# A change to a kernel

A Trainium2 kernel in raw Bass. Each change is traced through the code before it is run; then its result is given, and at the end why.

## The inputs

From the reference program:

~~~python
kernel_name = 'mk_gnn_resnorm_d4_gnn_r64_3a9c32'
~~~

The reference program's inputs, by name, type and shape:

~~~text
x: float32 [100000, 32]
src: int32 [25000]
dst: int32 [25000]
edge_type_86: int32 [25000]
edge_weight: float32 [25000]
L1_gnn_w: float32 [4, 32, 32]
L1_gnn_fc_w: float32 [1, 64]
L1_gnn_fc_b: float32 [1]
L1_gnn_bias: float32 [32]
L2_gnn_weight: float32 [16, 32, 32]
L2_gnn_w_comp: float32 [86, 16]
L2_gnn_self_loop_weight: float32 [32, 32]
L2_gnn_A1_w: float32 [32, 32]
L2_gnn_A1_b: float32 [32]
L2_gnn_A2_w: float32 [32, 32]
L2_gnn_A2_b: float32 [32]
L2_gnn_rel_emb: float32 [86, 32]
~~~

## The kernel

This version passes the check below. Parts that the changes do not touch are left out, as marked.

~~~python
from contextlib import ExitStack, contextmanager
import concourse.bass as bass
from concourse import mybir
ALU = mybir.AluOpType
ACT = mybir.ActivationFunctionType
AX = mybir.AxisListType
F32 = mybir.dt.float32
F16 = mybir.dt.float16
BF16 = mybir.dt.bfloat16
I32 = mybir.dt.int32
P = 128
BIG = 1.0e30
EPS = 1e-5
class Steps:
    def __init__(self, eng, sem, trips=None):
        self.eng, self.sem, self.n, self.off, self.trips, self.dyn = eng, sem, 0, None, trips, 0
    def plus(self, a, b):
        return b if a is None else a + b
    def do(self, ins):
        ins.then_inc(self.sem, 1)
        self.n += 1
    def wait(self, behind=0):
        v = self.off
        if self.dyn:
            v = self.plus(v, self.trips * self.dyn)
        self.eng.wait_ge(self.sem, self.plus(v, self.n - behind))
    def seq(self, ins):
        self.do(ins)
        self.wait()
# ... lines 30 to 47 left out
def gnn_resnorm(nc, x, src, dst, etype, eweight, w1, fc_w, fc_b, bias1, w2, w_comp, w_self, A1w, A1b, A2w, A2b,
                rel_emb, out):
    N, D = x.shape
    E = src.shape[0]
    T = -(-E // P)
    EP = P * T
# ... lines 54 to 57 left out
    NB_COL = 256
    NA_CH = -(-(N + 1) // (NB_COL * P))
    HB_COL = 784
    HH = HB_COL // 2
    HA_CH = -(-(N + 1) // (HB_COL * P))
    NT_ROWS = HA_CH * P * HB_COL
    CU = 4
# ... lines 65 to 78 stand in the diff
    OOB = 2 * N
    NODE_P = 125
    NROWS = N // NODE_P
    CH = 20
    CR = NROWS // CH
    GT = 4
    NG = T // GT
    assert K_STEPS - 4 == ROUNDS - 1 and T % (2 * U) == 0 and T % GT == 0 and D == 32 and NROWS % CH == 0 and NG % 2 == 1
    ctx = ExitStack()
    with ctx:
# ... lines 89 to 95 stand in the diff
        list_d = [nc.dram_tensor("sums_by_list0", (ZROW + 1, TW), F32).ap(),
                  nc.dram_tensor("sums_by_list1", (ZROW + 1, D), F32).ap()]
        pay_d = nc.dram_tensor("payload", (ZROW + 1, 4), F32).ap()
# ... lines 99 to 106 stand in the diff
        RB = sb("RB", [P, T * RW])
# ... lines 108 to 117 stand in the diff
        e_f = lambda name: sb(name, [P, T], F32)
        srci, dsti, etyi = e_i("srci"), e_i("dsti"), e_i("etyi")
# ... lines 120 to 126 stand in the diff
        xsi, xdi = e_i("xsi"), e_i("xdi")
        act0 = e_f("act0")
        osi, odi = xsi, etyi
        c1, c2, c3, ginf = e_f("c1"), e_f("c2"), e_f("c3"), b_s
        t1w = sb("t1w", [P, CW])[:, :]
        vq = wide_f("posf")
        posf = vq[:, 0:T]
        qi, ti = sb("qi", [P, LW], I32), sb("ti", [P, LW], I32)
        dmask, dfirst, dend = e_f("dmask"), e_f("dfirst"), e_f("dend")
        t1c, t2c, t3 = wide_f("t1"), wide_f("t2"), e_f("t3")
        t1, t2 = t1c[:, 0:T], t2c[:, 0:T]
        iota_h = sb("iota_h", [P, NA_CH * P], F16)
        ident = sb("ident", [P, P])
# ... lines 140 to 211 left out
        bdy, bdm = sb("bdy", [P, GT * D]), sb("bdm", [P, GT * D])
# ... lines 213 to 224 left out
        xt = sb("xt", [P, 2, P])
# ... lines 226 to 228 left out
        xg = sb("xg", [P, 2, P])
# ... lines 230 to 232 left out
        car = sb("car", [P, D])
        tl = sb("tl", [P, D])
        RC = 2 * U
# ... lines 236 to 239 left out
        nxs = (sb("nx", [P, CR * D])[:, :], YW[:, at + GT * P:at + GT * P + CR * D])
        assert at + GT * P + CR * D <= CW * D
# ... lines 242 to 247 stand in the diff
        s_in = sem("edges_loaded")
        s_w = sem("weights_loaded")
        s_bd = sem("basis_weights_loaded")
        s_zr = sem("zero_row_set")
        s_ztab = sem("zero_rows_written")
        s_const = sem("pool_constants_ready")
# ... lines 254 to 259 left out
        s_tick = [sem(f"tick_{e}") for e in ("pool", "act", "dve", "pe", "sp")]
# ... lines 261 to 280 left out
        s_tail = sem("tails_ready")
        s_carry = sem("carries_ready")
        s_tab = sem("table_tile_ready")
        s_tabw = sem("table_written")
# ... lines 285 to 295 left out
        s_x1, s_x1w = sem("x1_ready"), [sem(f"x1_{side}_written") for side in ("dst", "src")]
        s_srt = [sem(f"sorted_{side}_staged") for side in ("dst", "src")]
        s_sget = [[sem(f"sorted_{side}_landed{h}") for h in range(2)] for side in ("dst", "src")]
        s_gw = sem("single_attention_written")
        s_sort, s_dup = sem("sorted_steps"), sem("repeated_attention_ready")
# ... lines 301 to 307 stand in the diff
        s_wb = sem("blocks_built")
        s_ei = sem("exponentials_wanted")
# ... lines 310 to 318 left out
        s_fst, s_fget = sem("list_rows_staged"), [sem(f"list_rows_landed{h}") for h in range(2)]
# ... lines 320 to 340 left out
        s_rmm = sem("relation_rows_ready")
        s_rcp = sem("relation_rows_copied")
# ... lines 343 to 349 stand in the diff
        dense = lambda a, w: a[0:EP, :].rearrange("(p t) d -> p (t d)", t=T)
        PASS_OUT_DST = 0
# ... lines 352 to 359 left out
        def list_dma(pool, v, n, a, b, w, table, scatter=False):
            with pool.Fori(0, n) as i:
                for h in range(2):
                    pool.wait_ge(s_lslot[v], i * 2 + (list_slot_count(a, b, n) + h))
                    pool.sem_inc(s_tick[0], 1)
                    for j in range(CU):
                        off = bass.IndirectOffsetOnAxis(ap=cidx[:, h, j:j + 1], axis=0)
                        row = cring[:, h, j * w:(j + 1) * w]
# ... lines 368 to 410 left out
        def _(sp):
# ... lines 412 to 416 left out
            sp.dma_start(relf[0:NR, NB:RW], rel_emb).then_inc(s_w, 16)
# ... lines 418 to 428 left out
            sp.dma_start(b_fcb[:, :], fc_b.partition_broadcast(P)).then_inc(s_w, 16)
            for j in range(4):
# ... lines 431 to 444 stand in the diff
                flat = tab[0:ZROW, :].rearrange("(p j) w -> p (j w)", p=P)
                width = CW * tab.shape[1]
                for at_ in range(0, width, width // 2):
                    sp.dma_start(flat[:, at_:at_ + width // 2], RB[:, 0:width // 2]).then_inc(s_expzw, 16)
# ... lines 449 to 455 left out
            def node_store(c, b=0):
                sp.wait_ge(s_nok, c + 1)
                sp.sem_inc(s_tick[4], 1)
                sp.dma_start(node_rows(out, c), nxs[b][0:NODE_P, :]).then_inc(s_nout, 16)
            def node_stored(c):
                sp.wait_ge(s_nout, c * 16 + 16)
                sp.sem_inc(s_tick[4], 1)
# ... lines 463 to 469 left out
            with sp.Fori(0, CH // 2 - 1) as m:
                for b in range(2):
# ... lines 472 to 481 stand in the diff
            def write_list(v, n, tile, w, k=0):
                sp.wait_ge(s_ltab[v], k + 1)
                sp.sem_inc(s_tick[4], 1)
# ... lines 485 to 489 left out
            n0 = sp.value_load(trips_i[0][0:1, 0:1], min_val=1, max_val=CW // (2 * CU))
# ... lines 491 to 495 left out
            write_list(1, n1, SW, D)
            with sp.Fori(0, K_STEPS - 4) as k:
# ... lines 498 to 504 stand in the diff
                sp.wait_ge(s_pput[h], nd * (16 * CU))
                sp.sem_inc(s_tick[4], 1)
# ... lines 507 to 514 stand in the diff
            for h in range(2):
                sp.wait_ge(s_tput[h], ns * (16 * CU))
# ... lines 517 to 528 stand in the diff
            pool.memset(ones[:, :], 1.0).then_inc(s_const, 1)
            pool.memset(up[:, :], 1.0).then_inc(s_const, 1)
            pool.memset(low[:, :], 1.0).then_inc(s_const, 1)
            pool.iota(iota_h[:, :], pattern=[[1, NA_CH * P]], base=0, channel_multiplier=0,
                      allow_small_or_imprecise_dtypes=True).then_inc(s_const, 1)
            pool.wait_ge(s_const, 5)
            pool.affine_select(out=ident[:, :], in_=ident[:, :], compare_op=ALU.not_equal, fill=1.0, base=0,
                               pattern=[[-1, P]], channel_multiplier=1).then_inc(s_const, 1)
            pool.affine_select(out=up[:, :], in_=up[:, :], compare_op=ALU.is_gt, fill=0.0, base=0,
                               pattern=[[1, P]], channel_multiplier=-1).then_inc(s_const, 1)
            pool.affine_select(out=low[:, :], in_=low[:, :], compare_op=ALU.is_gt, fill=0.0, base=0,
                               pattern=[[-1, P]], channel_multiplier=1).then_inc(s_const, 1)
            pool.iota(iota_w, pattern=[[1, HB_COL]], base=0, channel_multiplier=0,
                      allow_small_or_imprecise_dtypes=True).then_inc(s_const, 1)
            pool.iota(ramp_c[:, :], pattern=[[-1, LW]], base=CW, channel_multiplier=0,
                      allow_small_or_imprecise_dtypes=True).then_inc(s_const, 1)
            pool.iota(pb[:, 0:1], pattern=[[1, 1]], base=0, channel_multiplier=CW,
                      allow_small_or_imprecise_dtypes=True).then_inc(s_const, 1)
            pool.iota(pneg[:, :], pattern=[[1, 1]], base=0, channel_multiplier=-1,
                      allow_small_or_imprecise_dtypes=True).then_inc(s_const, 1)
            pool.iota(pb[:, 1:2], pattern=[[1, 1]], base=CW, channel_multiplier=T,
                      allow_small_or_imprecise_dtypes=True).then_inc(s_const, 1)
            pool.wait_ge(s_ids, 1)
            gather_edges(pool, x[:, :], xsi, XS, D, s_xs)
# ... lines 553 to 559 stand in the diff
            pool.wait_ge(s_fullw, 16)
            list_dma(pool, 0, n0, 0, 0, TW, full_d[:, :])
# ... lines 562 to 565 left out
            pool.wait_ge(s_ltabw[0], n0 * 16)
            pool.sem_inc(s_tick[0], 1)
            def fetch_rows(n, idx, table, dest, staged_s, landed_s, k=0):
                width = 2 * CU * D
                get0, step0 = (n * (16 * CU), n * 4) if k else (0, 0)
                def take(h, at_, landed):
                    pool.wait_ge(landed_s[h], landed)
                    pool.sem_inc(s_tick[0], 1)
                    pool.tensor_copy(out=dest[:, bass.ds(at_, CU * D)], in_=ring[:, h, 0:CU * D]).then_inc(staged_s, 1)
                def issue(h, i, staged):
                    pool.tensor_copy(out=aidx[:, h, 0:CU], in_=idx[:, bass.ds(i * (2 * CU) + h * CU, CU)]
                                     ).then_inc(staged_s, 1)
                    pool.wait_ge(staged_s, staged)
                    pool.sem_inc(s_tick[0], 1)
                    for j in range(CU):
                        pool.indirect_dma_start(out=ring_row(h, j, D), out_offset=None, in_=table,
                                                in_offset=bass.IndirectOffsetOnAxis(ap=aidx[:, h, j:j + 1], axis=0)
                                                ).then_inc(landed_s[h], 16)
                plus = lambda a, b: a + b if k else b
                for h in range(2):
                    issue(h, 0, plus(step0, h + 1))
                with pool.Fori(1, n) as i:
                    for h in range(2):
                        take(h, i * width + (h * CU * D - width), plus(get0, i * (16 * CU)))
                        issue(h, i, plus(step0, i * 4 + 2 * h))
                for h in range(2):
                    take(h, n * width + (h * CU * D - width), n * (16 * CU * (k + 1)))
# ... lines 593 to 609 left out
            def put_rest(trip, first, n, put_s):
                with pool.Fori(first, n) as i:
                    trip(i)
                for h in range(2):
                    pool.wait_ge(put_s[h], n * (16 * CU))
                    pool.sem_inc(s_tick[0], 1)
# ... lines 616 to 625 left out
            for k in range(K_STEPS - 3):
                pool.wait_ge(s_ltabw[1], n1 * (16 * (k + 1)))
                pool.sem_inc(s_tick[0], 1)
                list_dma(pool, 1, n1, k + 2, k + 2, D, list_d[1][:, :])
                if k + 1 < STEP_PUTS:
# ... lines 631 to 649 stand in the diff
                        pool.wait_ge(s_aput[h], i * (16 * CU))
                        pool.sem_inc(s_tick[0], 1)
# ... lines 652 to 654 left out
                    pool.sem_inc(s_tick[0], 1)
# ... lines 656 to 659 left out
                for h in range(2):
                    pool.wait_ge(s_aget[h], i * (16 * CU) + 16 * CU)
                    pool.sem_inc(s_tick[0], 1)
                    for j in range(CU):
                        pool.indirect_dma_start(out=attd_d[:, :], out_offset=bass.IndirectOffsetOnAxis(
                            ap=aidx[:, h, CU + j:CU + j + 1], axis=0), in_=ring_row(h, j, D), in_offset=None,
                            bounds_check=EP - 1, oob_is_err=False).then_inc(s_aput[h], 16)
# ... lines 667 to 670 left out
            for h in range(2):
                pool.wait_ge(s_aput[h], m0 * (16 * CU))
                pool.sem_inc(s_tick[0], 1)
# ... lines 674 to 676 left out
            for h in range(2):
                pool.wait_ge(s_aput[h], n0 * (16 * CU))
                pool.sem_inc(s_tick[0], 1)
            put_rows(ns, qi, SA, D, att_d[:, :], s_dset, s_dput, EP - 1)
            def out_src_slot(n, b):
                pool.wait_ge(s_oslot, n + 1)
                pool.sem_inc(s_tick[0], 1)
# ... lines 684 to 687 left out
            pool.wait_ge(s_nout, 16 * CH)
# ... lines 689 to 695 stand in the diff
            pool.indirect_dma_start(out=out[:, :], out_offset=bass.IndirectOffsetOnAxis(ap=cidx[:, 0, 0:1], axis=0),
# ... lines 697 to 699 left out
            for b in range(2):
                pool.wait_ge(s_oland[b], 16 * U * ROUNDS)
            for h in range(2):
                pool.wait_ge(s_land[h], land_count(PASS_OUT_DST, ROUNDS - 1))
        def bc3(ap, n):
            return ap.unsqueeze(2).to_broadcast([ap.shape[0], ap.shape[1], n])
# ... lines 706 to 708 left out
        def _(dve):
# ... lines 710 to 969 left out
            def expand(t3_, bits=range(7, -1, -1)):
# ... lines 971 to 978 stand in the diff
            dve.wait_ge(s_nout, 16 * CH)
# ... lines 980 to 1002 left out
            nd, ns = (dve.value_load(trips_i[v][0:1, 0:1], min_val=1, max_val=CW // (2 * CU)) for v in (2, 3))
# ... lines 1004 to 1029 left out
            pos, row = lkey[:, 0:CW], lval[:, 0:CW]
# ... lines 1031 to 1037 left out
                                          op1=ALU.mult))
            st.do(V.tensor_scalar(drow[:, 0:T], row[:, 0:T], float(OOB), None, ALU.add))
# ... lines 1040 to 1045 stand in the diff
            expand(posf[:, :].unsqueeze(2))
            st.seq(V.scalar_tensor_tensor(out=posf[:, :], in0=posf[:, :], scalar=-1.0, in1=t1[:, :], op0=ALU.add,
# ... lines 1048 to 1067 left out
            def carries():
                dve.sem_inc(s_tail, 1)
# ... lines 1070 to 1077 stand in the diff
                if enter:
# ... lines 1079 to 1092 stand in the diff
                st.do(V.tensor_scalar(t2[:, :], t2[:, :], t1[:, T - 1:T], None, ALU.mult))
                st.wait()
# ... lines 1095 to 1103 stand in the diff
                st.do(V.tensor_scalar(ends[:, 0:T - 1], mask[:, 1:T], -1.0, 1.0, ALU.mult, ALU.add))
                st.do(V.tensor_reduce(tm[:, :], fcar[:, :], AX.X, ALU.max))
# ... lines 1106 to 1118 left out
            def chunk(t, i, w=D):
                return t[:, bass.ds(i * (RC * w), RC * w)].rearrange("p (t d) -> p t d", d=w)
            cols2 = lambda t, i: t[:, bass.ds(i * RC, RC)]
            def norm_chunk(tiles, i, sq_area=None):
# ... lines 1123 to 1143 left out
                for m, t in enumerate(tiles):
                    st.do(V.tensor_tensor(chunk(t, i), chunk(t, i), bc3(part(roots, m), D), ALU.mult))
                st.wait()
# ... lines 1147 to 1153 stand in the diff
                    st.seq(V.tensor_reduce(mean, chunk(t, i), AX.X, ALU.add))
                    st.seq(V.scalar_tensor_tensor(out=chunk(t, i), in0=bc3(mean, D), scalar=-1.0 / D, in1=chunk(t, i),
                                                  op0=ALU.mult, op1=ALU.add))
                    dve.sem_inc(s_sqw, 1)
                def variance(i):
                    dve.wait_ge(s_sqr, sq0 + i + 1)
                    st.seq(V.tensor_reduce(halves_[i % 2], areas[i % 2].rearrange("p (t d) -> p t d", d=D), AX.X, ALU.add))
                    dve.sem_inc(s_rtw, 1)
                def scale(i):
                    dve.wait_ge(s_rtr, rt0 + i + 1)
                    st.seq(V.reciprocal(inv, halves_[i % 2]))
                    st.do(V.tensor_tensor(chunk(t, i), chunk(t, i), bc3(inv, D), ALU.mult))
                    if both:
                        st.seq(V.reciprocal(all_roots[i % 2], all_roots[i % 2]))
                        st.do(V.tensor_tensor(cols2(rr, i), all_roots[i % 2], halves_[i % 2], ALU.mult))
                    st.wait()
                    last_ops(i)
                for i in range(ROUNDS + 2):
                    if i < ROUNDS:
                        center(i)
                    if i >= 2:
                        scale(i - 2)
                    if 1 <= i <= ROUNDS:
                        variance(i - 1)
# ... lines 1178 to 1184 stand in the diff
                st.do(V.memset(lkey, 0.0))
                st.do(V.memset(lval, 0.0))
# ... lines 1187 to 1460 left out
            for i in range(3, ROUNDS):
                first_parts(i)
# ... lines 1463 to 1485 stand in the diff
                out=chunk(XD, i), in0=chunk(XD, i), scalar=1 + ALPHA, in1=chunk(S, i), op0=ALU.mult, op1=ALU.add)), none)
            dve.sem_inc(s_x1, 1)
            i4 = e4w[:, :].rearrange("p (j w) -> p j w", w=4)
# ... lines 1489 to 1495 left out
            st.do(V.tensor_scalar(qi[:, 0:CW], t1c[:, :], float(ZROW), None, ALU.add))
            st.do(V.memset(ti[:, CW:LW], OOB))
# ... lines 1498 to 1508 stand in the diff
                dve.sem_inc(tick, 1)
# ... lines 1510 to 1573 left out
            def add_first(scale):
                with sg.trip_loop(2) as i:
                    e = sq_p[:, 0:2 * CU * D].rearrange("p (t d) -> p t d", d=D)
                    rows = SA[:, bass.ds(i * (2 * CU * D), 2 * CU * D)].rearrange("p (t d) -> p t d", d=D)
# ... lines 1578 to 1580 left out
                    sg.seq(V.tensor_tensor(rows, rows, e, ALU.add))
                    dve.sem_inc(tick, 1)
# ... lines 1583 to 1588 stand in the diff
                st.seq(V.tensor_scalar(hi, chunk(XS, i), 0.0, None, ALU.add))
                st.seq(V.tensor_tensor(lo, chunk(XS, i), hi, ALU.subtract))
# ... lines 1591 to 1654 left out
            dve.wait_ge(s_rcp, NG + 1)
            with st.loop(ROUNDS, 1 + 13 * RG) as i:
                relation_groups(i)
            dve.wait_ge(s_self, NG + 2)
# ... lines 1659 to 1664 left out
            st.seq(V.tensor_tensor(S[:, :], S[:, :], Y[:, :], ALU.add))
            st.seq(V.tensor_scalar(S[:, :], S[:, :], 0.0, None, ALU.max))
# ... lines 1667 to 1673 stand in the diff
                norm_chunk((XD,), i, sq_area=sq_s)
            held, row, rowsq, heldx = c3, y4[:, 0, :], y4[:, 1, :], cidx[:, 0, 0:1]
# ... lines 1676 to 1678 left out
            st.seq(V.tensor_reduce(tm[:, :], t2[:, :], AX.X, ALU.add))
# ... lines 1680 to 1686 stand in the diff
                    return V.tensor_scalar(ridx[:, h, :], cols(idx, i, h), 0.0, None, ALU.add)
                return fill
            def out_dst(i):
# ... lines 1690 to 1696 left out
                if not isinstance(i, int):
                    last = S[:, bass.ds(i * (RC * D) - D, D)]
# ... lines 1699 to 1724 left out
        def _(act):
            A = nc.scalar
# ... lines 1727 to 1764 left out
            def norm_acts(t, areas, between=None, both=False):
                sq0, rt0 = nsquare[0], nroot[0]
                for i in range(ROUNDS + 1):
                    if i < ROUNDS:
                        act.wait_ge(s_sqw, sq0 + i + 1)
                        A.activation(areas[i % 2], t[:, i * RC * D:(i + 1) * RC * D], ACT.Square).then_inc(s_sqr, 1)
                    if i:
                        half = roots[:, ((i - 1) % 2) * RC:((i - 1) % 2 + 1) * RC]
                        act.wait_ge(s_rtw, rt0 + i)
                        if both:
                            A.activation(all_roots[(i - 1) % 2], half, ACT.Sqrt, scale=ROOTS["all"][0] / D,
                                         bias=eps_t["all"][:, 0:1])
                        A.activation(half, half, ACT.Sqrt, scale=ROOTS["norm"][0] / D,
                                     bias=eps_t["norm"][:, 0:1]).then_inc(s_rtr, 1)
                        if between:
                            between(i - 1)
                nsquare[0] += ROUNDS
                nroot[0] += ROUNDS
            def copy_transposed(i, b):
                act.wait_ge(s_ohT, i + 1)
                act.sem_inc(tick, 1)
                for k in range(2):
                    last = A.activation(ohaT[b][:, 2 * k:2 * k + 2, :].rearrange("p j n -> p (j n)"),
# ... lines 1788 to 1792 left out
            with act.Fori(0, nd) as k:
                for b in range(2):
# ... lines 1795 to 1797 left out
                    for m in range(2):
                        last = A.activation(rhi[1 - b][:, 2 * m:2 * m + 2, :].rearrange("p c n -> p (c n)"),
                                            bank[m][:, :], ACT.Copy)
                    last.then_inc(s_rhi, 1)
# ... lines 1802 to 1804 left out
            A.activation(t2[:, :], t2[:, :], ACT.Sqrt).then_inc(s_sro, 1)
# ... lines 1806 to 1808 left out
            n0 = act.value_load(trips_i[0][0:1, 0:1], min_val=1, max_val=CW // (2 * CU))
            act.wait_ge(s_ltabw[0], n0 * 16)
            act.sem_inc(tick, 1)
            A.activation(RB[:, 0:T * D], YW[:, 0:T * D], ACT.Copy).then_inc(s_val0, 1)
# ... lines 1813 to 1843 stand in the diff
                act.sem_inc(tick, 1)
# ... lines 1845 to 1848 left out
                A.activation(xg[:, j % 2, :].rearrange("p (t d) -> p t d", d=D), edges_g(t3_, g),
                             ACT.Copy).then_inc(s_stg[k], 1)
            act.wait_ge(s_ei, 1)
            A.activation(z4w[:, :], z4w[:, :], ACT.Exp).then_inc(s_eo, 1)
            act.wait_ge(s_trips[3], 1)
            ns = act.value_load(trips_i[3][0:1, 0:1], min_val=1, max_val=CW // (2 * CU))
# ... lines 1855 to 1916 left out
        def _(pe):
# ... lines 1918 to 1962 left out
            def rank_counts(i, b):
# ... lines 1964 to 1973 left out
                for j in range(4):
                    g = bank[5 + j // 2][:, (j % 2) * NB_COL:(j % 2 + 1) * NB_COL]
                    for c in range(NA_CH):
                        for m, part in enumerate((rhi, rlo)):
                            last = M.matmul(g, ohaT[b][:, j, c * P:(c + 1) * P], part[b][:, c, :],
# ... lines 1979 to 2011 left out
            with pe.Fori(0, K_STEPS - 4) as k:
                pe.wait_ge(s_tail, k + (n_carry + 1))
                pe.sem_inc(tick, 1)
                M.matmul(bank[7][:, 0:D], dcar[:, :], tl[:, :], start=True, stop=True).then_inc(s_carry, 1)
            n_carry += K_STEPS - 4
            carry(dcar, D)
# ... lines 2018 to 2039 stand in the diff
                last = M.transpose(bank[4][:, h * P:(h + 1) * P], tl[:, h:h + 1].to_broadcast([P, P]), ident[:, :])
            last.then_inc(s_tr, 1)
# ... lines 2042 to 2045 left out
            ns = pe.value_load(trips_i[3][0:1, 0:1], min_val=1, max_val=CW // (2 * CU))
            pe.sem_inc(s_dxtp, 2)
            pe.sem_inc(s_dhp, 2)
            with pe.Fori(0, ns) as k:
                for b in range(2):
# ... lines 2051 to 2053 left out
                    M.transpose(bank[b][:, 0:P], xg[:, b, :], ident[:, :]).then_inc(s_dxtp, 1)
# ... lines 2055 to 2060 left out
            def relation_row(g):
                pe.wait_ge(s_rcp, g + 1)
                pe.sem_inc(tick, 1)
                for c in range(GT):
                    last = M.transpose(bank[0][:, 0:256].bitcast(F16)[:, c * P:(c + 1) * P],
# ... lines 2066 to 2069 left out
                for c in range(GT):
                    for k in range(3):
                        last = M.matmul(bank[1][:, c * RW:(c + 1) * RW], ohr[:, c * P:(c + 1) * P], rel3[:, k, :],
# ... lines 2073 to 2134 left out
~~~

## The check

Each version is built for the chip and then run in the instruction-level simulator with its race detector on. The run must end, and the outputs must be finite and agree with the reference within bounds. A version can fail by a data race, a semaphore race, a deadlock, NaN or inf, wrong values, a read of memory that it has not written, or a refusal by the build. The simulator fills memory that was never written with NaN and refuses most reads of bytes that still belong to an earlier tile. The race detector takes semaphore waits and drains, with what follows from them, as order. Queue order serves between TensorE's matmuls and transposes, except in the row-tile case below; on another engine it does not order a compute instruction's write after an earlier compute instruction's read, whatever the distance. It also counts as data races, when nothing orders them, two engines on one PSUM bank and 32-partition quadrant, reads included; two matmuls from different row tiles of one tiling mode into one bank and quadrant; and two Pool instructions in which different Q7 cores both read or both write the same 16 partitions, the cores being counted from each operand's start partition. A wait on an engine's compute instruction covers its earlier compute instructions. Most reads of SBUF or PSUM bytes last written under another tensor's name are refused, padding included.

## Change 1, to the kernel above

~~~diff
--- before.py
+++ after.py
@@ -65,14 +65,14 @@
     CW = 200
     LW = CW + 2 * CU
     TW = D + 4
-    ZERO_DMAS = 13
+    ZERO_DMAS = 11
     ZROW = P * CW
     U = 14
     ROUNDS = T // (2 * U)
     LAND = 16 * U
     RW = 48
     MAGIC = 12582912.0
-    PAIRS = 17
+    SINGLES = 13
     STEP_PUTS = 6
     K_STEPS = 10
     ALPHA = 0.1
@@ -89,7 +89,6 @@
         sb = lambda name, shape, dt=F32: ctx.enter_context(nc.sbuf_tensor(name, shape, dt))
         sem = lambda name: ctx.enter_context(nc.semaphore(name))
         nt_d = nc.dram_tensor("node_table", (NT_ROWS, 4), F32).ap()
-        agg_d = nc.dram_tensor("appnp_table", (ZROW + 1, D), F32).ap()
         att_d = nc.dram_tensor("attention_table", (ZROW + 1, D), F32).ap()
         rgcn_d = nc.dram_tensor("rgcn_table", (ZROW + 1, D), F32).ap()
         full_d = nc.dram_tensor("sums_by_edge", (ZROW + 1, TW), F32).ap()
@@ -99,8 +98,9 @@
         exp_d = nc.dram_tensor("list1_values_by_edge", (EP, D), F32).ap()
         attd_d = nc.dram_tensor("attention_by_edge", (EP, D), F32).ap()
         inv_d = nc.dram_tensor("repeated_edges_by_src", (P * CW, 4), F32).ap()
-        x1_d = [nc.dram_tensor(f"x1_{side}_by_edge", (ZROW + 1, D), F32).ap() for side in ("dst", "src")]
+        x1_d = nc.dram_tensor("x1_by_edge", (ZROW + 1 + EP, D), F32).ap()
         bank = [ctx.enter_context(nc.psum_tensor(f"bank{i}", [P, 512], F32)) for i in range(8)]
+        pmask, pfirst, pend = bank[3][:, 0:256], bank[3][:, 256:512], bank[2][:, 0:256]
         XS = sb("XS", [P, T * D])
         XD, YW, SW = sb("XD", [P, T * D]), sb("YW", [P, CW * D]), sb("SW", [P, CW * D])
         Y, S = YW[:, 0:T * D], SW[:, 0:T * D]
@@ -108,10 +108,12 @@
         RC0 = 2 * U
         v3 = lambda t, w=D: t.rearrange("p (t d) -> p t d", d=w)
         XS3, XD3, Y3, S3 = v3(XS[:, :]), v3(XD[:, :]), v3(Y[:, :]), v3(S[:, :])
-        SRD, SRS = RB[:, 0:CW * D], SW[:, 0:CW * D]
+        SRD, SRS = RB[:, 0:CW * D], YW[:, 0:CW * D]
         SA = YW[:, 0:CW * D]
         sq_n = [RB[:, CW * D + b * RC0 * D:CW * D + (b + 1) * RC0 * D] for b in range(2)]
-        assert CW * D + 2 * RC0 * D <= T * RW
+        XT0 = CW * D + 2 * RC0 * D
+        xt4 = [RB[:, XT0 + b * 512:XT0 + (b + 1) * 512] for b in range(2)]
+        assert XT0 + 2 * 512 <= T * RW
         ring = sb("ring", [P, 2, U * D])
         ridx = sb("ridx", [P, 2, U], I32)
         e_i = lambda name: sb(name, [P, T], I32)
@@ -120,7 +122,7 @@
         ew = e_f("ew")
         srcf, dstf = e_f("srcf"), e_f("dstf")
         rows0 = sb("rows0", [P, LW], I32)
-        tmpi, moved, bitw = rows0[:, 0:T], dsti, srci
+        tmpi, moved = rows0[:, 0:T], dsti
         wide_f = lambda name: sb(name, [P, CW])
         smask, sfirst, send, ks = wide_f("a_s"), wide_f("b_s"), wide_f("a_d"), wide_f("b_d")
         a_s, b_s, a_d, b_d = (t[:, 0:T] for t in (smask, sfirst, send, ks))
@@ -242,6 +244,7 @@
         nr1 = roots[:, 0:CR]
         nsq3 = v3(nsq)
         dupay, drow = nxs[0][:, 0:CW * 4], nxs[0][:, CW * 4:CW * 4 + LW].bitcast(I32)
+        si = drow
         assert CW * 4 + LW <= CR * D
         sq_p = prods[:, :, :].rearrange("p a b -> p (a b)")
         s_pad = sem("padding_set")
@@ -301,7 +304,8 @@
         s_dset, s_dput = sem("repeated_attention_staged"), [sem(f"repeated_attention_written{h}") for h in range(2)]
         s_tset, s_tput = sem("repeated_targets_staged"), [sem(f"repeated_targets_written{h}") for h in range(2)]
         s_al = sem("attention_loaded")
-        s_sstg, s_sxtp, s_sxtc = sem("single_staged"), sem("single_transposed"), sem("single_copied")
+        s_sxtp, s_sxtc = sem("single_transposed"), sem("single_copied")
+        s_listed = sem("listed_x1_rows_merged")
         s_shp, s_sgo = sem("single_products_ready"), sem("single_products_copied")
         s_dstg, s_dxtp, s_dxtc = sem("sorted_group_staged"), sem("sorted_group_transposed"), sem("sorted_group_copied")
         s_dhp, s_dhpu = sem("head_products_ready"), sem("head_products_used")
@@ -343,7 +347,8 @@
         s_msg, s_msgu = sem("basis_products_ready"), sem("basis_products_used")
         NODE_STEPS = 14
         ROWS_AHEAD = 4
-        assert CH % 2 == 0 and NG == 2 * (PAIRS + ROUNDS) + 1 == 7 * ROUNDS
+        assert CH % 2 == 0 and NG == 7 * ROUNDS == 4 * (SINGLES - 1) + 1 and SINGLES <= 2 * ROUNDS
+        single_groups = [range(4 * k, min(4 * k + 4, NG)) for k in range(SINGLES)]
         block = ctx.enter_context(nc.Block())
         edges = lambda a: a[0:(P - 1) * T].rearrange("(p t) -> p t", t=T)
         edges_last = lambda a: a[(P - 1) * T:E].rearrange("(p t) -> p t", p=1)
@@ -431,14 +436,14 @@
                 sp.dma_start(wf[32 * j:32 * j + 32, :].rearrange("i (b o) -> i b o", b=NB),
                              w2.rearrange("b i o -> i b o")).then_inc(s_bd, 16)
             sp.wait_ge(s_zr, 1)
-            for tab in (agg_d, att_d, rgcn_d, full_d, *list_d, *x1_d):
+            for tab in (att_d, rgcn_d, full_d, *list_d, x1_d):
                 sp.dma_start(tab[ZROW:ZROW + 1, :], zrow[0:1, 0:tab.shape[1]]).then_inc(s_ztab, 16)
             sp.dma_start(pay_d[ZROW:ZROW + 1, :], zrow4[:, :]).then_inc(s_ztab, 16)
             sp.wait_ge(s_expz, 1)
             sp.dma_start(inv_d.rearrange("(p j) w -> p (j w)", p=P), nxs[0][:, 0:CW * 4]).then_inc(s_expzw, 16)
             for tab in (exp_d, attd_d):
                 sp.dma_start(dense(tab, D), RB[:, 0:T * D]).then_inc(s_expzw, 16)
-            for tab in (agg_d, att_d, rgcn_d, full_d, *x1_d):
+            for tab in (att_d, rgcn_d, full_d, x1_d):
                 gap = (ZROW - EP) * tab.shape[1] // P
                 sp.dma_start(tab[EP:ZROW, :].rearrange("(p r) w -> p (r w)", p=P), RB[:, 0:gap]).then_inc(s_expzw, 16)
             for tab in list_d:
@@ -472,10 +477,6 @@
                     node_next(m * 2 + b, b)
             for b in range(2):
                 node_next(CH - 2 + b, b, None)
-            def write_table(tab, n, k=0):
-                sp.wait_ge(s_tab, k + n)
-                sp.sem_inc(s_tick[4], 1)
-                sp.dma_start(dense(tab, D), S[:, :]).then_inc(s_tabw, 16)
             wide = lambda tab, w, n: tab[0:P * n, :].rearrange("(p j) w -> p (j w)", p=P)
             sp.wait_ge(s_full, 1)
             sp.dma_start(wide(full_d, TW, T), RB[:, 0:T * TW]).then_inc(s_fullw, 16)
@@ -498,7 +499,6 @@
                 write_list(1, n1, SW, D, k + 1)
             sp.wait_ge(s_exp, 1)
             sp.dma_start(Y, dense(exp_d, D)).then_inc(s_expl, 16)
-            write_table(agg_d, 1)
             sp.wait_ge(s_trips[2], 1)
             nd = sp.value_load(trips_i[4][0:1, 0:1], min_val=1, max_val=CW // (2 * CU))
             for h in range(2):
@@ -507,8 +507,9 @@
             sp.dma_start(e4w[:, :], inv_d.rearrange("(p j) w -> p (j w)", p=P)).then_inc(s_invl, 16)
             for k, rows in enumerate((XD, XS)):
                 sp.wait_ge(s_x1, k + 1)
-                sp.dma_start(dense(x1_d[k], D), rows[:, :]).then_inc(s_x1w[k], 16)
-            sp.wait_ge(s_sgo, NG + 2)
+                at_ = k * (ZROW + 1)
+                sp.dma_start(x1_d[at_:at_ + EP, :].rearrange("(p t) d -> p (t d)", t=T), rows[:, :]).then_inc(s_x1w[k], 16)
+            sp.wait_ge(s_sgo, SINGLES)
             sp.dma_start(dense(att_d, D), S[:, :]).then_inc(s_gw, 16)
             sp.wait_ge(s_trips[3], 1)
             ns = sp.value_load(trips_i[3][0:1, 0:1], min_val=1, max_val=CW // (2 * CU))
@@ -517,12 +518,14 @@
                 sp.sem_inc(s_tick[4], 1)
                 sp.wait_ge(s_aput[h], n0 * (16 * CU))
                 sp.sem_inc(s_tick[4], 1)
+            sp.wait_ge(s_listed, 1)
             sp.dma_start(S[:, :], dense(attd_d, D)).then_inc(s_attl, 16)
             for h in range(2):
                 sp.wait_ge(s_dput[h], ns * (16 * CU))
                 sp.sem_inc(s_tick[4], 1)
             sp.dma_start(Y, dense(att_d, D)).then_inc(s_al, 16)
-            write_table(rgcn_d, 2)
+            sp.wait_ge(s_tab, 1)
+            sp.dma_start(dense(rgcn_d, D), S[:, :]).then_inc(s_tabw, 16)
         @block.gpsimd
         def _(pool):
             pool.memset(ident[:, :], 0.0).then_inc(s_const, 1)
@@ -553,7 +556,7 @@
             pool.wait_ge(s_ntw, 16 * HA_CH)
             gather_edges(pool, nt_d[:, :], srci, S, 4, s_ns)
             gather_edges(pool, x[:, :], xdi, XD, D, s_xd)
-            pool.wait_ge(s_ztab, 16 * 9)
+            pool.wait_ge(s_ztab, 16 * 7)
             pool.wait_ge(s_expzw, 16 * ZERO_DMAS)
             pool.wait_ge(s_trips[0], 1)
             n0 = pool.value_load(trips_i[0][0:1, 0:1], min_val=1, max_val=CW // (2 * CU))
@@ -631,19 +634,15 @@
                     put_dup(k + 1)
             list_dma(pool, 1, n1, K_STEPS - 1, K_STEPS - 1, D, exp_d[:, :], scatter=True)
             put_rest(put_dup, STEP_PUTS, nd, s_pput)
-            pool.wait_ge(s_tab, 1)
-            pool.memset(SRD, 0.0).then_inc(s_const, 1)
-            pool.wait_ge(s_tabw, 16)
-            fetch_rows(n0, rows0, agg_d[:, :], YW, s_fst, s_fget)
             pool.wait_ge(s_trips[3], 1)
             ns = pool.value_load(trips_i[3][0:1, 0:1], min_val=1, max_val=CW // (2 * CU))
             pool.wait_ge(s_qi, 1)
-            pool.wait_ge(s_const, 14)
             pool.wait_ge(s_x1w[0], 16)
-            fetch_rows(ns, qi, x1_d[0][:, :], SRD, s_srt[0], s_sget[0])
+            fetch_rows(ns, qi, x1_d[:, :], SRD, s_srt[0], s_sget[0])
+            pool.wait_ge(s_x1w[1], 16)
+            fetch_rows(ns, si, x1_d[:, :], SRS, s_srt[1], s_sget[1])
             pool.wait_ge(s_gw, 16)
-            pool.wait_ge(s_x1w[1], 16)
-            fetch_rows(ns, qi, x1_d[1][:, :], SRS, s_srt[1], s_sget[1])
+            fetch_rows(n0, rows0, x1_d[:, :], SW, s_fst, s_fget)
             def att_trip(i, first=False):
                 for h in range(2):
                     if not first:
@@ -689,7 +688,7 @@
             with pool.Fori(0, ROUNDS) as k:
                 for b in range(2):
                     out_src_slot(k * 2 + b, b)
-            pool.wait_ge(s_tabw, 32)
+            pool.wait_ge(s_tabw, 16)
             fetch_rows(n0, rows0, rgcn_d[:, :], YW, s_fst, s_fget, 1)
             dma_pass(pool, PASS_OUT_DST, D, out[:, :], scatter=True, limit=N - 1)
             pool.wait_ge(s_held, 1)
@@ -971,8 +970,9 @@
                 back = lambda ap: ap[:, ::-1, :]
                 for b in bits:
                     n, w = 1 << b, t3_.shape[2]
-                    st.seq(V.tensor_scalar(bitw[:, n:T], moved[:, n:T], b, 1, ALU.logical_shift_right, ALU.bitwise_and))
-                    st.seq(V.copy_predicated(back(t3_[:, n:T, :]), back(bitw[:, n:T].unsqueeze(2).to_broadcast(
+                    bitp = pmask.bitcast(I32)
+                    st.seq(V.tensor_scalar(bitp[:, n:T], moved[:, n:T], b, 1, ALU.logical_shift_right, ALU.bitwise_and))
+                    st.seq(V.copy_predicated(back(t3_[:, n:T, :]), back(bitp[:, n:T].unsqueeze(2).to_broadcast(
                         [P, T - n, w])), back(t3_[:, 0:T - n, :])))
             d4 = dupay.rearrange("p (j w) -> p j w", w=4)
             dve.wait_ge(s_ns, 16 * T)
@@ -1040,6 +1040,11 @@
             st.seq(V.scalar_tensor_tensor(out=pos[:, 0:T], in0=d4[:, 0:T, 0], scalar=float(-OOB), in1=posf[:, :], op0=ALU.add,
                                           op1=ALU.mult))
             st.do(V.tensor_scalar(d4[:, 0:T, 2], pos[:, 0:T], float(OOB), None, ALU.add))
+            st.do(V.tensor_scalar(row[:, 0:T], d4[:, 0:T, 0], float(ZROW), None, ALU.is_equal))
+            st.wait()
+            st.seq(V.scalar_tensor_tensor(out=row[:, 0:T], in0=t3[:, :], scalar=1.0, in1=row[:, 0:T], op0=ALU.add,
+                                          op1=ALU.mult))
+            st.seq(V.tensor_tensor(d4[:, 0:T, 3], d4[:, 0:T, 0], row[:, 0:T], ALU.add))
             st.do(V.tensor_copy(d4[:, 0:T, 0], t3[:, :]))
             st.wait()
             dve.sem_inc(s_dupr, 1)
@@ -1070,8 +1075,11 @@
                 ncarry[0] += 1
                 dve.wait_ge(s_carry, ncarry[0])
             def segment_sums(src3, dst3, width, mask, first, T=T, enter=None):
+                st.do(V.tensor_copy(pmask[:, 0:T], mask[:, :]))
+                st.do(V.tensor_copy(pfirst[:, 0:T], first[:, :]))
+                st.wait()
                 for d in range(width):
-                    st.do(V.tensor_tensor_scan(dst3[:, :, d], mask[:, :], src3[:, :, d], 0.0, ALU.mult, ALU.add))
+                    st.do(V.tensor_tensor_scan(dst3[:, :, d], pmask[:, 0:T], src3[:, :, d], 0.0, ALU.mult, ALU.add))
                 st.wait()
                 st.seq(V.tensor_scalar(tl[:, 0:width], dst3[:, T - 1, :], 0.0, None, ALU.add))
                 carries()
@@ -1079,14 +1087,17 @@
                     return enter(first)
                 st.seq(V.tensor_copy(car[:, 0:width], bank[7][:, 0:width]))
                 for d in range(width):
-                    st.do(V.scalar_tensor_tensor(out=dst3[:, :, d], in0=first[:, :], scalar=car[:, d:d + 1],
+                    st.do(V.scalar_tensor_tensor(out=dst3[:, :, d], in0=pfirst[:, 0:T], scalar=car[:, d:d + 1],
                                                  in1=dst3[:, :, d], op0=ALU.mult, op1=ALU.add))
                 st.wait()
             def spread_back(t3_, width, mask_end, key, T=T, t1=t1, t2=t2, enter=None):
-                st.seq(V.tensor_scalar(t1[:, :], mask_end[:, :], -1.0, 1.0, ALU.mult, ALU.add))
-                st.seq(V.tensor_tensor(t3_, t3_, bc3(mask_end[:, :], width), ALU.mult))
+                st.do(V.tensor_scalar(t1[:, :], mask_end[:, :], -1.0, 1.0, ALU.mult, ALU.add))
+                st.do(V.tensor_scalar(pmask[:, 0:T], mask_end[:, :], -1.0, 1.0, ALU.mult, ALU.add))
+                st.seq(V.tensor_copy(pend[:, 0:T], mask_end[:, :]))
+                st.seq(V.tensor_tensor(t3_, t3_, bc3(pend[:, 0:T], width), ALU.mult))
                 for d in range(width):
-                    st.do(V.tensor_tensor_scan(t3_[:, ::-1, d], t1[:, ::-1], t3_[:, ::-1, d], 0.0, ALU.mult, ALU.add))
+                    st.do(V.tensor_tensor_scan(t3_[:, ::-1, d], pmask[:, 0:T][:, ::-1], t3_[:, ::-1, d], 0.0, ALU.mult,
+                                               ALU.add))
                 st.do(V.tensor_scalar(t2[:, :], key[:, :], key[:, T - 1:T], None, ALU.is_equal))
                 st.wait()
                 st.do(V.tensor_scalar(tl[:, 0:width], t3_[:, 0, :], 0.0, None, ALU.add))
@@ -1095,9 +1106,10 @@
                 carries()
                 if enter:
                     return enter(t2)
+                st.do(V.tensor_copy(pfirst[:, 0:T], t2[:, :]))
                 st.seq(V.tensor_copy(car[:, 0:width], bank[7][:, 0:width]))
                 for d in range(width):
-                    st.do(V.scalar_tensor_tensor(out=t3_[:, :, d], in0=t2[:, :], scalar=car[:, d:d + 1],
+                    st.do(V.scalar_tensor_tensor(out=t3_[:, :, d], in0=pfirst[:, 0:T], scalar=car[:, d:d + 1],
                                                  in1=t3_[:, :, d], op0=ALU.mult, op1=ALU.add))
                 st.wait()
             def segment_ends(mask, fcar, ends, T=T):
@@ -1147,7 +1159,7 @@
             nsquare, nroot = [0], [0]
             def norm_run(t, areas, first_ops, last_ops, both=False):
                 halves_ = [roots[:, b * RC:(b + 1) * RC] for b in range(2)]
-                inv, mean = tl[:, 0:RC], car[:, 0:RC]
+                inv, mean = bank[2][:, 256:256 + RC], bank[2][:, 256 + RC:256 + 2 * RC]
                 sq0, rt0 = nsquare[0], nroot[0]
                 def center(i):
                     first_ops(i)
@@ -1178,7 +1190,6 @@
                 nsquare[0] += ROUNDS
                 nroot[0] += ROUNDS
             none = lambda i: None
-            st.do(V.tensor_copy(t3[:, :], t2[:, :]))
             st.wait()
             def make_list(v, act, n, to_row, stride):
                 cs = Steps(dve, s_lst[v], list_trips(v, act, n))
@@ -1463,23 +1474,18 @@
             dve.wait_ge(s_expl, 16)
             st.seq(V.tensor_tensor(Y, Y, RB[:, 0:T * D], ALU.add))
             segment_sums(Y3, S3, D, dmask, dfirst)
-            dve.sem_inc(s_tab, 1)
             def spread_sums():
                 dve.wait_ge(s_mm, 1)
                 st.seq(V.tensor_copy(u_all[:, :], bank[6][:, 0:2 * NH * D]))
-                st.seq(V.reciprocal(t2[:, :], t3[:, :]))
-                st.seq(V.tensor_tensor(c1[:, :], c1[:, :], t2[:, :], ALU.mult))
-                st.seq(V.tensor_tensor(c1[:, :], c1[:, :], act0[:, :], ALU.mult))
                 dve.wait_ge(s_sro, 2)
                 st.seq(V.reciprocal(c3[:, :], c3[:, :]))
-                st.seq(V.tensor_scalar(c3[:, :], c3[:, :], 1.0 - ALPHA, None, ALU.mult))
-                dve.wait_ge(s_tabw, 16)
                 spread_back(S3, D, dend, dstf)
-                st.seq(V.tensor_tensor(S3, S3, bc3(c3[:, :], D), ALU.mult))
-            def listed_rows(m):
+                st.seq(V.tensor_scalar(pend[:, 0:T], c3[:, :], 1.0 - ALPHA, None, ALU.mult))
+                st.seq(V.tensor_tensor(S3, S3, bc3(pend[:, 0:T], D), ALU.mult))
+            def listed_rows(m, rows3):
                 dve.wait_ge(s_fst, trips0 * (4 * m))
                 dve.sem_inc(tick, 1)
-                expand(Y3)
+                expand(rows3)
             dve.wait_ge(s_xd, 16 * T)
             spread_sums()
             norm_run(XD, sq_n, lambda i: st.seq(V.scalar_tensor_tensor(
@@ -1498,11 +1504,12 @@
             st.seq(V.scalar_tensor_tensor(out=t2c[:, :], in0=i4[:, :, 2], scalar=float(-OOB), in1=vq[:, :], op0=ALU.add,
                                           op1=ALU.mult))
             st.seq(V.tensor_scalar(ti[:, 0:CW], t2c[:, :], float(OOB), None, ALU.add))
+            st.do(V.memset(si[:, CW:LW], ZROW))
+            st.seq(V.scalar_tensor_tensor(out=t1c[:, :], in0=i4[:, :, 3], scalar=float(-ZROW), in1=vq[:, :], op0=ALU.add,
+                                          op1=ALU.mult))
+            st.seq(V.tensor_scalar(si[:, 0:CW], t1c[:, :], float(ZROW), None, ALU.add))
             dve.sem_inc(s_qi, 1)
-            listed_rows(1)
-            st.seq(V.tensor_tensor(Y3, Y3, bc3(c1[:, :], D), ALU.mult))
-            st.seq(V.scalar_tensor_tensor(out=XS[:, :], in0=XS[:, :], scalar=1 + ALPHA, in1=Y, op0=ALU.mult, op1=ALU.add))
-            norm_run(XS, sq_n, none, none)
+            norm_run(XS, sq_n, lambda i: st.seq(V.tensor_scalar(chunk(XS, i), chunk(XS, i), 1 + ALPHA, None, ALU.mult)), none)
             dve.sem_inc(s_x1, 1)
             def logits(rows, k, z):
                 dve.wait_ge(s_srt[1 - k], ns * 4)
@@ -1583,6 +1590,10 @@
             segment_sums(SA3, SA3, D, smask, sfirst, T=CW, enter=add_first)
             spread_back(SA3, D, send, ks, T=CW, t1=t1c, t2=t2c, enter=add_first)
             dve.sem_inc(s_dup, 1)
+            st.seq(V.tensor_copy(pend[:, 0:T], act0[:, :]))
+            listed_rows(1, S3)
+            st.seq(V.copy_predicated(XS3, bc3(pend.bitcast(I32)[:, 0:T], D), S3))
+            dve.sem_inc(s_listed, 1)
             sq_2 = (sq_p[:, 0:RC * D], nxs[0][:, 0:RC * D])
             def parts16(i):
                 hi, lo = (chunk16(i)[:, :, k, :] for k in range(2))
@@ -1667,7 +1678,7 @@
             dve.sem_inc(s_tab, 1)
             def table_read():
                 dve.wait_ge(s_oslot, 2 * ROUNDS)
-                dve.wait_ge(s_tabw, 32)
+                dve.wait_ge(s_tabw, 16)
             table_read()
             with st.loop(ROUNDS, 1 + 8) as i:
                 st.seq(V.tensor_tensor(chunk(XD, i), chunk(XD, i), chunk(S, i), ALU.add))
@@ -1680,7 +1691,7 @@
             st.do(V.tensor_scalar(heldx, tm[:, :], float(OOB), None, ALU.add))
             st.seq(V.tensor_tensor(t3[:, :], dend[:, :], held[:, :], ALU.subtract))
             out_rows(dstf, t3, odi)
-            listed_rows(2)
+            listed_rows(2, Y3)
             def out_fill(rows, idx):
                 def fill(i, h):
                     V.tensor_scalar(slot(h), cols(rows, i, h, D), 0.0, None, ALU.add)
@@ -1813,31 +1824,21 @@
             act.wait_ge(s_sri, 2)
             A.activation(c3[:, :], c3[:, :], ACT.Sqrt).then_inc(s_sro, 1)
             norm_acts(XD, sq_n)
-            act.wait_ge(s_x1, 1)
-            act.sem_inc(s_sxtc, 2)
-            act.sem_inc(s_sgo, 2)
-            def single_stage(g, b):
-                act.wait_ge(s_sxtp, g + 1)
-                act.sem_inc(tick, 1)
-                A.activation(xg[:, b, :], XD[:, bass.ds(g * (GT * D), GT * D)], ACT.Copy).then_inc(s_sstg, 1)
-            def single_copy(g, b):
-                act.wait_ge(s_sxtp, g + 3)
-                act.wait_ge(s_shp, g + 1)
-                act.sem_inc(tick, 1)
-                A.activation(xt[:, b, :], bank[b][:, 0:P], ACT.Copy).then_inc(s_sxtc, 1)
-            def single_out(g, b):
-                act.wait_ge(s_shp, g + 3)
-                act.sem_inc(tick, 1)
-                A.activation(S[:, bass.ds(g * (GT * D), GT * D)], bank[6 + b][:, 0:P], ACT.Copy).then_inc(s_sgo, 1)
-            def single_pair(k):
-                for work in (single_stage, single_copy, single_out):
-                    for b in range(2):
-                        work(k * 2 + b, b)
-            with act.Fori(0, PAIRS) as k:
-                single_pair(k)
-            norm_acts(XS, sq_n, lambda k: single_pair(k + PAIRS))
-            for work in (single_stage, single_copy, single_out):
-                work(NG - 1, 0)
+            def single_copy(k):
+                n = len(single_groups[k]) * P
+                act.wait_ge(s_sxtp, k + 1)
+                A.activation(xt4[k % 2][:, 0:n], bank[k % 2][:, 0:n], ACT.Copy).then_inc(s_sxtc, 1)
+            def single_out(k):
+                n = len(single_groups[k]) * P
+                act.wait_ge(s_shp, k + 1)
+                A.activation(S[:, 4 * k * P:4 * k * P + n], bank[6 + k % 2][:, 0:n], ACT.Copy).then_inc(s_sgo, 1)
+            def singles(i):
+                for k in (2 * i, 2 * i + 1):
+                    if k < SINGLES:
+                        single_copy(k)
+                    if 1 <= k <= SINGLES:
+                        single_out(k - 1)
+            norm_acts(XS, sq_n, singles)
             edges_g = lambda t3_, g: t3_[:, bass.ds(g * GT, GT), 0:D]
             def stage(k, t3_, g, j):
                 act.wait_ge(s_xtp[k], free(g, j))
@@ -2018,22 +2019,26 @@
             pe.wait_ge(s_wb, 1)
             M.matmul(bank[6][:, 0:2 * NH * D], ones[0:D, :], udiag[:, :], start=True, stop=True).then_inc(s_mm, 1)
             carry(dbak, D)
-            pe.sem_inc(s_sxtp, 2)
-            pe.sem_inc(s_shp, 2)
-            def single_groups(k, n):
-                for b in range(n):
-                    pe.wait_ge(s_sstg, k * 2 + (b + 1))
-                    pe.wait_ge(s_sxtc, k * 2 + (b + 1))
-                    pe.sem_inc(tick, 1)
-                    M.transpose(bank[b][:, 0:P], xg[:, b, :], ident[:, :]).then_inc(s_sxtp, 1)
-                for b in range(n):
-                    pe.wait_ge(s_sxtc, k * 2 + (b + 3))
-                    pe.wait_ge(s_sgo, k * 2 + (b + 1))
-                    pe.sem_inc(tick, 1)
-                    M.matmul(bank[6 + b][:, 0:P], xt[:, b, :], bdm[:, :], start=True, stop=True).then_inc(s_shp, 1)
-            with pe.Fori(0, PAIRS + ROUNDS) as k:
-                single_groups(k, 2)
-            single_groups(PAIRS + ROUNDS, 1)
+            def single_transposes(k):
+                if k >= 2:
+                    pe.wait_ge(s_sxtc, k - 1)
+                for j, g in enumerate(single_groups[k]):
+                    last = M.transpose(bank[k % 2][:, j * P:(j + 1) * P], XD[:, g * P:(g + 1) * P], ident[:, :])
+                last.then_inc(s_sxtp, 1)
+            def single_products(k):
+                pe.wait_ge(s_sxtc, k + 1)
+                if k >= 2:
+                    pe.wait_ge(s_sgo, k - 1)
+                for j, g in enumerate(single_groups[k]):
+                    last = M.matmul(bank[6 + k % 2][:, j * P:(j + 1) * P], xt4[k % 2][:, j * P:(j + 1) * P], bdm[:, :],
+                                    start=True, stop=True)
+                last.then_inc(s_shp, 1)
+            pe.wait_ge(s_x1, 1)
+            single_transposes(0)
+            for k in range(SINGLES):
+                if k + 1 < SINGLES:
+                    single_transposes(k + 1)
+                single_products(k)
             key_rows(7)
             pe.wait_ge(s_trw, 8)
             for h in range(NH):
~~~

### Trace

**Step 1. Hunks in order.**
- Constants: `ZERO_DMAS` goes from 13 to 11, and `SINGLES = 13` replaces `PAIRS`.
- DRAM and PSUM: `agg_d` goes and the two `x1_d` tables become one. `pmask`, `pfirst` (bank 3) and `pend` (bank 2) are named.
- SBUF: `SRS` moves from SW to YW, `xt4` is placed in RB, `bitw` goes, `si = drow`.
- Semaphores: `s_listed` arrives, `s_sstg` goes. The assert on NG changes.
- SP: zero lists, no `write_table`, new x1 addresses, waits on `s_sgo`, `s_listed`, `s_tab`.
- Pool: 7 zero rows, no memset of `SRD`, fetches reordered.
- DVE: predicate in PSUM, payload column 3, masks in PSUM, `inv` and `mean` in bank 2, no copy to t3, simpler XS, listed rows merged later.
- ACT and PE: the single attention runs in 13 batches of up to four groups.

**Step 2. Constants and zero counts.** ROUNDS = 7 and U = 14 give T = 196, NG = 49 = 4·12+1, and 13 ≤ 14, so the assert holds. The last batch is `range(48, 49)`. Zero rows: att, rgcn, full, two lists, x1, plus pay make 7, matching `16 * 7`. Gap DMAs: inv 1, exp and attd 2, four tables 4, two lists twice 4, in all 11.

**Step 3. Space in RB.** XT0 = 6400 + 2·28·32 = 8192. Adding 1024 gives 9216, at most 196·48 = 9408. `SRD` ends at 6400 and `sq_n` at 8192, so the three areas are disjoint.

**Step 4. The x1 table.** ZROW = 25600 and EP = 25088. The dst side fills rows 0..25087, the gap and row 25600 are zeroed, and the src side starts at 25601 and fills EP rows to 50688. The table has ZROW+1+EP = 50689 rows. Nothing overlaps.

**Step 5. The src index.** Column 3 is `d4[...,0] + (t3+1)*(d4[...,0] == ZROW)`. An unlisted edge t3 gives 25601+t3, its own src row; a listed one keeps its dst-side row. `st.wait()` and two `st.seq` separate the chain, and column 0 is overwritten by t3 only afterwards. `row` is also read by the earlier `drow` write, but the `st.seq` that writes `pos` waits between. Does column 3 carry anything else? The lines around it are left out.
`si` is written after e4w, which SP loads only after the `s_pput` waits, so the old readers of `drow` are done. Its pad is set by `memset(si[:, CW:LW], ZROW)`, and `s_qi` follows the last seq.

**Step 6. PSUM operands.** The Trainium skill says a VectorE instruction may take only one tensor input from PSUM. Scan: pmask in PSUM, source in SBUF. `scalar_tensor_tensor`: pfirst in PSUM, car and data in SBUF. `copy_predicated`: mask in PSUM, data in SBUF. Norm: mean or inv in PSUM, chunk in SBUF. All PSUM writes are F32 or I32, so the 4-byte write rule holds. The widest mask is CW = 200 of 256 columns, and inv and mean fill columns 256..311 of bank 2. Each view is written by DVE with a wait before it is read.

**Step 7. Bank collisions on 2 and 3.** Printed PE and ACT lines name banks 0, 1, 4, 5, 6, 7. Some PE and ACT lines are left out, so their use of banks 2 and 3 cannot be read; nothing printed shows an overlap.

**Step 8. Single batches.** First trip: PE waits `s_x1` 1 and transposes batch 0 to bank 0 and batch 1 to bank 1. Product 0 waits `s_sxtc` 1. ACT runs copy 0, copy 1, out 0.
Middle, k = 6: transposes(7) wait `s_sxtc` 6, so copy 5 has emptied bank 1. Products(6) wait 7 copies and `s_sgo` 5, so out 4 has emptied bank 6.
`xt4[0]` is rewritten by copy 6 after out 4, which waited `s_shp` 5, hence product 4 has read it.
Last: singles(6) runs copy 12, out 11, out 12; `s_sgo` ends at 13 = SINGLES. Four products fill 512 columns, one bank, each start-and-stop on its own columns, so cleared bits harm nothing.

**Step 9. Deadlock around XS norm.** DVE's XS norm waits for ACT's roots, ACT between roots waits for PE, and PE waits only for `s_x1` 1, already given. SP stores XS at `s_x1` 2, then waits `s_sgo`. No cycle. S is written by single_out only after `s_x1`, when DVE has finished reading S in the XD norm.

**Step 10. Pool order.** Fetch dst waits `s_qi` and `s_x1w[0]`; fetch src waits `s_x1w[1]`; fetch of rows0 into SW waits `s_gw`, the DMA that read S. YW's old reader, `segment_sums(Y3, S3...)`, ends before `s_qi`. Ring and aidx reuse inside the fetches is closed by `take`'s `landed_s` wait, which covers the DMAs, and by the `staged_s` wait, which covers earlier Pool compute instructions. Removing the fourteenth `s_const` increment goes with its only printed wait at 14.

**Step 11. SRS and SA share YW.** `logits` reads SRS after `s_srt`, and SA is filled later. Lines that fill SA are left out; the printed order puts `logits` first. The k index of `fetch_rows(n0, ..., 1)` still follows one k = 0 fetch on `s_fst`, so its counts stand.

**Step 12. The lost memset.** Columns of SRD past ns trips now hold older RB data. RB 0:7056 was stored by SP as `RB[:, 0:T*TW]`, so the bytes are written. Could an exponential of old data overflow? The logit lines are left out; the SRS tail was never cleared in the printed lines either, which does not settle it. This remains a risk.

**Step 13. Merge of listed rows.** `pend` takes act0, whose float pattern is used as the predicate; 0.0 is false and 1.0 true. act0 was formerly a multiplier. S is rebuilt by expand, XS is written after `s_srt` for src, which follows `s_x1w[1]`, so the store of XS has been read out. `s_listed` then frees S for the attd load. The rows0 fetch is earlier in Pool's queue than the attention trips, so SP's wait closes no cycle.

**Step 14. s_tab and s_tabw.** One increment of `s_tab` remains, SP waits 1, and Pool and DVE wait 16 on `s_tabw`. Consistent. With c1 unused by the sum, dropping the t3 copy strands no printed reader: the next printed use writes t3 first.

**Step 15. Weighing.** No printed line carries a fault. The riskiest new access is the DVE use of banks 2 and 3, with the uncleared SRD tail second. The riskiest one that printed lines close is the fetch into SW, closed by `pool.wait_ge(s_gw, 16)`. The forecast is a pass; if it fails, a bank conflict is the likeliest way.

Verdict before the run: it passes the check (chance of passing: 71 in 100).

### Result

The version failed with a data race.

~~~text
PsumBankConflict: PSUM bank conflict (core 0): PE WRITE(bank7) and the earlier Activation READ(bank7) both use PSUM bank 7, partitions 0-31, and nothing orders them: the earlier instruction is Activation instruction #596 and engine PE is only synchronized with Activation instructions through #595.
Prior Instruction I-11069 : ACT Activation wait:S[single_products_ready]>=12 out=[dt.float32@SW_set+5632:[[6400, 128], [1, 512]]] in=[dt.float32@bank7_set:[[512, 128], [1, 512]], 0, 1, 0] func=ActivationFunctionType.Copy  update:S[single_products_copied]++1
Current Instruction I-12492 :  PE Matmult wait:S[tails_ready]>=14 out=[dt.float32@bank7_set:[[512, 128], [1, 4]]] in=[dt.float32@tl_set:[[32, 128], [1, 4]], dt.float32@sbak_set:[[128, 128], [1, 128]]] start_tensor_calc=True stop_tensor_calc=True tile_size=(128, 128) tile_position=(0, 0)  update:S[carries_ready]++1
~~~

## Trying a fix

The message pairs the PE matmul waiting `tails_ready` >= 14, a four-column carry into bank 7, with Activation #596. That one waits `single_products_ready` >= 12 and writes SW from column 5632 = 4·11·128, so it is `single_out(11)`. PE's last waits there are `s_sxtc` 13 and, for k = 12, `s_sgo` 11. The latter covers `single_out(10)`; in `singles(6)`, copy 12 comes before out 11, so neither covers out 11. Before the change, PE's last wait on a copy also covered out 47, bank 7's last reader, since group 48 was copied after it. The new batches and their order lost that. A repair can make PE wait for the last outs before banks 6 and 7 are used again. One wait for `SINGLES` after the loop covers outs 11 and 12, both banks at once.

~~~diff
--- before.py
+++ after.py
@@ -2040,4 +2040,5 @@
                     single_transposes(k + 1)
                 single_products(k)
+            pe.wait_ge(s_sgo, SINGLES)
             key_rows(7)
             pe.wait_ge(s_trw, 8)
~~~

The thirteenth `s_sgo` increment comes from `single_out(12)`, behind `single_out(11)` on the same engine, so every later PE write to banks 6 and 7 follows both reads. ACT reaches it with products PE has already issued, and the XS norm needs nothing later from PE, so no cycle arises. What remains is a second fault behind the first: DVE's new use of banks 2 and 3 beside left-out PE and ACT lines, or the uncleared SRD tail. Chance of passing: 77 in 100.

The patched version passed the check.

The run confirms that the wait for all 13 outs closes the reported pair. It cures the fault and keeps the batches; the result comes from the simulator, not a chip. It does not show that out 12's share was needed, since bank 6's next writer stands in left-out lines. The wait gives up any overlap of `key_rows(7)` with the last outs. Nearer the reporting carry, in left-out lines, is likely another place.

## Why change 1 failed

The deciding rule is the check's and the Trainium skill's PSUM page: two engines on one bank and quadrant need ordering, reads included. By that page a chip would be harmed if the two overlap: error 1004 and wrong data. Whether they would meet in time is not run.

Before the change, ACT's queue put the copy of group 48 behind the last read of bank 7, and PE waited for that copy.

The trace in hindsight. Step 8 went wrong. It tested reuse inside the batch loop and closed the end with "`s_sgo` ends at 13 = SINGLES", without asking which engine waits for 13. In the printed lines only SP does, for storing S. The step even wrote the deciding ACT order, "copy 12, out 11, out 12", without drawing the consequence.

That bank 7 is used again could be gathered from printed lines. PE's carry matmul writes `bank[7][:, 0:D]` and raises `s_carry`; `carries()` waits for `s_carry` and is called by `segment_sums` and `spread_back`, which run later on `SA3`, there with D = 32 columns. The call behind the four-column carry stands in lines left out. Step 7 looked for collisions on banks 2 and 3, the newly named ones, and no step asked who next writes banks 6 and 7 after the loop. Step 15's "No printed line carries a fault" is thus false. Step 9's "PE waits only for `s_x1` 1" is false as well, since PE also waits for ACT through `s_sxtc` and `s_sgo`, though its finding of no cycle stands.

The risks that steps 7 and 12 left open, banks 2 and 3 and the uncleared tail, did not fail the check: the patched version passed with both as change 1 left them.

To carry over. When a pipelined loop over PSUM banks is rewritten, list the last access of each engine to each bank and check that the next access to the same bank and quadrant by another engine, read or write, is ordered after it, by a wait of its own or through other waits. The in-loop waits may stop a batch or two short.
